# A change to a kernel

A Trainium2 kernel in raw Bass. Each change is traced through the code before it is run; then its result is given, and at the end why.

## The kernel

This version passes the check below. Parts that the changes do not touch are left out, as marked.

~~~python
from contextlib import ExitStack
import concourse.bass as bass
from concourse import mybir
TOK, H, R, RANK, B = 1024, 512, 16, 16, 8
P = 128
KT = H // P
FC, FF = 11, 14
CH = 512
CR = 1376 - (FC - 1) * P
NC, NF = FC - 1, FF
G1, G2 = NC, NC + NF
S1, S2 = G1 - 2, G1 + NF - 4
KS = 96
# ... lines 14 to 20 stand in the diff
X11, X21, X22, XT1, XT2, XT3, XT4 = range(7)
# ... lines 22 to 32 stand in the diff
    ctx = ExitStack()
    with ctx:
        def sb(name, shape, dt, where=ctx):
            return where.enter_context(nc.sbuf_tensor(name, shape, dt))
        def sem(name):
            return ctx.enter_context(nc.semaphore(name))
        def v32(ap):
            return ap.bitcast(f32)
        ones = sb("ones", [P, P], f32r)
        mask = sb("mask", [P, CH], f32)
# ... lines 43 to 45 left out
        idx = sb("idx", [1, B], i32)
        xs = sb("xs", [P, 7, 2, 2, CH], f32r)
        wraw = sb("wraw", [P, 2, 4, 256], f32)
        wsum = sb("wsum", [P, 4, 256], f32)
        ws = sb("ws", [P, 2, 7, 2, 256], f32r)
        with ExitStack() as way:
            tadd = sb("tadd", [64, CH], f32, way)
            tsum = sb("tsum", [64, CH], f32, way)
            bdr = sb("bdr", [64, 2, H], f32, way)
        with ExitStack() as way:
            sb("skip_t", [P, 2, CH], f32, way)
            rt = sb("rt", [P, 2, CH], f32, way)
        with ExitStack() as way:
            xres = sb("xres", [P, 4, CH], f32, way)
        mu = sb("mu", [P, 2, 2, CH], f32)
        with ExitStack() as way:
            traw = sb("traw", [64, 4, 256], f32, way)
        wdr = sb("wdr", [P, 2, H], f32)
        with ExitStack() as way:
            raw0 = sb("bgu_raw0", [P, 4, CHUNK[0]], f32, way)
            stk0 = sb("stack0", [P, 4, CHUNK[0]], f32r, way)
# ... lines 67 to 73 left out
        vs = sb("vs", [P, KF, 4, 2, 256], f32r)
        with ExitStack() as way:
            sb("skip_0c", [P, TOK], f32, way)
            xa0 = sb("xa0", [P, KT, CH], f32, way)
            xa1 = sb("xa1", [P, KT, CH], f32, way)
# ... lines 79 to 85 stand in the diff
            xsum_f = sb("xsum_f", [P, 4, 2, CH], f32, way)
            sb("skip_6", [P, 3, TOK], f32, way)
            nx1 = sb("nx1", [P, KT, CH], f32, way)
            nx0 = sb("nx0", [P, KT, CH], f32, way)
            sqr = sb("sqr", [P, 2, CH], f32, way)
        with ExitStack() as way:
            sb("skip_11", [P, 11, TOK], f32, way)
            ad_raw = sb("ad_raw", [P, B, FC * RANK], f32, way)
        act = sb("act", [P, FF, TOK], f32)
# ... lines 95 to 103 stand in the diff
        N_BANK = [bank[0], bank[3]]
        DA_BANK, DB_BANK, DG_BANK = [bank[3], bank[7]], [bank[0], bank[2]], [bank[5], bank[1]]
        xa, nx = [xa0, xa1], [nx0, nx1]
# ... lines 107 to 115 stand in the diff
        vraw = wdr[:, :, :].rearrange("p a n -> p (a n)").rearrange("p (c m) -> p c m", m=256)
        jraw = wraw[:, :, :, :].rearrange("p a b n -> p (a b) n")
# ... lines 118 to 122 left out
        def act_at(f, t):
            return act[:, f, t * CH:(t + 1) * CH]
# ... lines 125 to 145 left out
        def w_of(g):
            return g + 2 if g < S1 else g + 4
        def unit_act(n):
            i, t = UNITS[n]
# ... lines 150 to 159 stand in the diff
        s_ad_ld, s_bd_ld = sem("ad_loaded"), sem("bd_loaded")
# ... lines 161 to 169 stand in the diff
        s_wsum = sem("w_sums")
        s_wahi, s_wbhi, s_walo, s_wblo = sem("w_blocks_hi"), sem("w_sums_hi"), sem("w_blocks_lo"), sem("w_sums_lo")
        s_q1, s_g, s_p4, s_p6, s_q2, s_p3, s_p7, s_l22 = (sem(n) for n in (
            "q1_done", "g_done", "p4_done", "p6_done", "q2_done", "p3_done", "p7_done", "l22_done"))
        s_ca, s_cm, s_cu = sem("q1_copied"), sem("g_copied"), sem("u2_copied")
        s_c11, s_c21 = [sem("c11_silu"), sem("c11_act")], [sem("c21_silu"), sem("c21_act")]
        s_s12, s_s22 = sem("c12_silu"), sem("c22_silu")
        s_c12, s_b22, s_l22r = sem("c12_summed"), sem("c22_summed"), sem("c22_with_lora")
# ... lines 178 to 186 left out
        s_ug, s_uu, s_us, s_um = sem("unit_gate"), sem("unit_up"), sem("unit_silu"), sem("unit_act")
        s_z, s_pre, s_res = sem("last_product"), sem("residual_with_copy"), sem("residual_added")
        s_v_ld, s_vsum, s_vhi, s_vlo = sem("v_loaded"), sem("v_sums"), sem("v_hi"), sem("v_lo")
        s_j_ld, s_jhi, s_jlo = sem("j_loaded"), sem("j_hi"), sem("j_lo")
        s_dsum, s_dca, s_dcm, s_dcu = sem("down_sums"), sem("down_q1_copied"), sem("down_g_copied"), sem("down_u2_copied")
        XC = {n: i + 1 for i, n in enumerate(("a0", "a1", "b0", "b1", "12", "22", "t1", "t2", "t3", "t4"))}
        XF = {n: i + 1 for i, n in enumerate(("11", "21", "12", "22", "t1", "t2", "t3", "t4"))}
        T_SLOT = (XT1, XT2, XT3, XT4)
        block = ctx.enter_context(nc.Block())
# ... lines 196 to 205 stand in the diff
                    sp.wait_ge(s_tlo, 2)
                if n >= 2:
                    sp.wait_ge(s_wdlo, n - 1)
                sp.dma_start(wdr[:, n % 2, :], wd_in[n]).then_inc(s_wd_ld[n % 2], 16)
            def load_stack(c):
# ... lines 211 to 213 left out
                for b in range(B):
                    row = RANK * (b % 2)
                    sp.dma_start(raw[c % 2][row:row + RANK, b // 2, 0:CHUNK[c]],
                                 bgu_in[ds(which[b], 1), :, first:first + CHUNK[c]].rearrange("o r m -> (o r) m")
                                 ).then_inc(s_raw_ld[c % 2], 16)
# ... lines 219 to 235 stand in the diff
            load_w(3)
            sp.dma_start(lnw[:, :], lnw_in[:, :]).then_inc(s_lnw, 16)
            load_w(4)
# ... lines 239 to 245 stand in the diff
            load_w(6)
            load_stack(4)
# ... lines 248 to 265 left out
            def load_v(k):
                if k >= 1:
                    sp.wait_ge(s_vlo, k)
                sp.dma_start(vraw, vs_in[k].rearrange("p (a m) -> p a m", a=4)).then_inc(s_v_ld, 16)
            load_v(0)
            for g in range(S1, S2 - 2):
                load_w(w_of(g + 2))
                if g > S1 and (g - S1) % 2 == 0:
                    load_v((g - S1) // 2)
# ... lines 275 to 282 stand in the diff
                if j == 0:
                    sp.wait_ge(s_c22f, S2 // 2)
                    sp.wait_ge(s_c12f, S2 // 2)
                    for h in range(4):
                        sp.dma_start(xres[:, h, :], xT_in[1, :, h, :]).then_inc(s_xr_ld[h], 16)
# ... lines 288 to 300 left out
            for h in range(3):
                sp.wait_ge(s_out[h], 32)
# ... lines 303 to 311 stand in the diff
                                    pattern=[[-RANK, 4], [0, P]], channel_multiplier=1).then_inc(s_mask, 1)
# ... lines 313 to 318 stand in the diff
            nc.gpsimd.memset(v32(tneg[KS:P, :, :]), 0.0).then_inc(s_pad, 1)
            pool.wait_ge(s_p4, S1)
            for t in range(2):
                nc.gpsimd.memset(v32(bd[t][KS:P, :, :]), 0.0).then_inc(s_pad_d, 1)
                nc.gpsimd.memset(v32(td[t][KS:P, :]), 0.0).then_inc(s_pad_d, 1)
        @block.scalar
        def _(a):
# ... lines 326 to 336 stand in the diff
                w_free(j)
# ... lines 338 to 344 stand in the diff
                    a.wait_ge(s_wsum, 3 * g + 3)
                    copy(ws[:, j % 2, 3:7, 0, :], wsum[:, :, :]).then_inc(s_wbhi, 1)
            def ca(j):
# ... lines 348 to 355 stand in the diff
            def cm(j):
# ... lines 357 to 361 left out
                copy(mu[:, j % 2, 0, :], G_BANK[j % 2][:, :]).then_inc(s_cm, 1)
# ... lines 363 to 369 left out
            def silu(out_ap, in_ap, scale=1.0):
                return nc.scalar.activation(out_ap, in_ap, ACT.Silu, scale=scale)
# ... lines 372 to 388 left out
            def stack_hi(c, t):
                if t == 0:
                    a.wait_ge(s_raw_ld[c % 2], 16 * B * (c // 2 + 1))
                    if c == 2:
                        a.wait_ge(s_uu, 4)
                    elif c >= 3:
                        a.wait_ge(s_p4, 2 * c - 4)
                part = (slice(2 * t, 2 * t + 2), slice(0, CHUNK[c]))
                copy(stk[c % 2][0:32, part[0], part[1]], raw[c % 2][0:32, part[0], part[1]]).then_inc(s_stkhi, 1)
                copy(stk[c % 2][64:KS, part[0], part[1]], raw[c % 2][0:32, part[0], part[1]]).then_inc(s_stkhi, 1)
            def unit_silu(n):
# ... lines 400 to 406 stand in the diff
                copy(flat[32:64, :], raw).then_inc(s_thi, 1)
            def t_neg():
                a.wait_ge(s_tlo, 1)
# ... lines 410 to 416 stand in the diff
                    a.wait_ge(s_stklo, 2 * len(CHUNK))
                elif n == 3:
                    a.wait_ge(s_p4, S1)
                copy(wdc[:, n, 0, :], wdr[:, n % 2, :]).then_inc(s_wdhi, 1)
            def hi_v(k):
                a.wait_ge(s_vsum, 4 * k + 4)
                copy(vs[:, k, :, 0, :], vraw).then_inc(s_vhi, 1)
            def hi_j(n):
# ... lines 425 to 430 left out
                copy(ws[:, j % 2, k, 0, :], jraw[:, k, :]).then_inc(s_jhi, 1)
            def act_c_ready(eng, u):
# ... lines 433 to 440 stand in the diff
                    eng.wait_ge((s_c21[1], s_c22f)[t], n // 2)
# ... lines 442 to 449 left out
            def hi_down(i):
# ... lines 451 to 463 left out
                copy(slot_f(i, 0), down_op(i)).then_inc(s_ahi, 1)
            def copy_q1():
                a.wait_ge(s_use, product_end(0))
                for i in range(2):
                    copy(DB_BANK[i][:, :], DA_BANK[i][:, :]).then_inc(s_dca, 1)
            def copy_g():
                a.wait_ge(s_use, product_end(1))
                a.wait_ge(s_wblo, G2)
                for i in range(2):
                    copy(dm5[:, i, :], DG_BANK[i][:, :]).then_inc(s_dcm, 1)
            def copy_u2():
                a.wait_ge(s_use, product_end(2))
                a.wait_ge(s_vlo, KF)
                for i in range(2):
                    copy(du2[:, i, :], DB_BANK[i][:, :]).then_inc(s_dcu, 1)
            def hi_ad():
                a.wait_ge(s_ad_ld, 16 * B)
# ... lines 481 to 492 left out
            def td_add(t):
                a.wait_ge(s_t, t + 1)
                for q in range(2):
                    half = slice(256 * q, 256 * q + 256)
# ... lines 497 to 507 left out
            def square(m):
# ... lines 509 to 516 left out
                to = third if (t, h) == (1, 2) else sqr[:, min(h, 1), :]
# ... lines 518 to 524 left out
            def rsqrt(t):
# ... lines 526 to 531 left out
                nc.scalar.activation(rt[:, 1, :], N_BANK[t][:, :], ACT.Abs_reciprocal_sqrt, bias=eps[:, 0:1], scale=1.0 / H
# ... lines 533 to 581 stand in the diff
            def group(j, last):
# ... lines 583 to 692 left out
            nc.scalar.dma_start(out[0, :, 3, 256:CH], xres_0(3)[:, 256:CH]).then_inc(s_out[3], 16)
        @block.vector
        def _(v):
            def sub(out_ap, raw, part):
# ... lines 697 to 706 stand in the diff
                v.wait_ge(s_wsum, 3 * g + 1)
                nc.vector.tensor_tensor(wsum[:, 2, :], wsum[:, 1, :], raw_w[:, 1, :], ALU.add).then_inc(s_wsum, 1)
# ... lines 709 to 719 stand in the diff
            def c12(j):
# ... lines 721 to 723 left out
                to = part if j % 2 == 0 else u2
                nc.vector.tensor_tensor(to, u2, G_BANK[j % 2][:, :], ALU.add).then_inc(s_c12, 1)
# ... lines 726 to 729 left out
            def c22_sum(j):
# ... lines 731 to 733 left out
                to = part if j % 2 == 0 else m5
# ... lines 735 to 762 left out
            def stack_lo(c, t):
                v.wait_ge(s_stkhi, 4 * c + 2 * t + 2)
                part = (slice(2 * t, 2 * t + 2), slice(0, CHUNK[c]))
                sub(stk[c % 2][32:64, part[0], part[1]], raw[c % 2][0:32, part[0], part[1]],
                    stk[c % 2][0:32, part[0], part[1]]).then_inc(s_stklo, 1)
            def unit_mul(n):
                v.wait_ge(s_us, n + 1)
# ... lines 770 to 790 stand in the diff
            def sums_v(k):
                v.wait_ge(s_v_ld, 16 * (k + 1))
                for q, (to, more) in enumerate(((3, 0), (0, 1), (1, 3), (2, 1))):
                    if q >= 1:
                        v.wait_ge(s_vsum, 4 * k + q)
                    nc.vector.tensor_tensor(vraw[:, to, :], vraw[:, to, :], vraw[:, more, :], ALU.add).then_inc(s_vsum, 1)
# ... lines 797 to 850 left out
            def td_sum(t):
# ... lines 852 to 855 left out
                for q in range(2):
                    rows, half = slice(32 * q, 32 * q + 32), slice(256 * q, 256 * q + 256)
                    nc.vector.tensor_tensor(tadd[rows, half], tadd[rows, half], T_BANK[t][rows, half], ALU.add
                                            ).then_inc(s_tsum, 1)
                for q in range(2):
                    rows, half = slice(32 * q, 32 * q + 32), slice(256 * q, 256 * q + 256)
# ... lines 862 to 868 left out
            def add_square(t, h):
# ... lines 870 to 876 left out
                more = third if (t, h) == (1, 2) else sqr[:, 1, :]
# ... lines 878 to 915 left out
            def x_sum(ph, i):
                x0, x1, s = (xa0, xa1, xsum_c) if ph == 0 else (nx0, nx1, xsum_f)
                if i == 0:
                    nc.vector.tensor_tensor(s[:, 0], x0[:, 0:2, :], x1[:, 0:2, :], ALU.subtract).then_inc(s_xsum[ph], 1)
                else:
                    v.wait_ge(s_xsum[ph], min(i, 2))
                    half = (x1[:, 2:4, :], x0[:, 0:2, :], x0[:, 2:4, :])[i - 1]
                    nc.vector.scalar_tensor_tensor(s[:, i], s[:, min(i - 1, 1)], -1.0, half, ALU.mult, ALU.subtract
                                                   ).then_inc(s_xsum[ph], 1)
            def lo_t(ph, i):
                lo_x(ph, (XC, XF)[ph][f"t{i + 1}"], xs[:, T_SLOT[i], 1], (xsum_c, xsum_f)[ph][:, i], xs[:, T_SLOT[i], 0])
# ... lines 927 to 980 stand in the diff
                    c22_sum(j - 1)
# ... lines 982 to 1129 left out
        def _(pe):
            mm = nc.tensor.matmul
            def product(z, j, w, c, start):
                for k in range(2):
                    for s, r in PASSES:
                        ins = mm(z[:, :], ws[:, j % 2, w, s, k * P:(k + 1) * P], xs[:, c, r, k, :],
                                 start=(start and k == 0 and s == 0 and r == 0), stop=(k == 1 and s == 1),
                                 skip_group_check=True)
                return ins
            def lora(z, c, cols, g, t, neg=False, alone=False):
                t_op = tneg[:, g, :] if neg else tgu[:, t, g, :]
                m = cols.stop - cols.start
                for q in range(2):
                    half = slice(256 * q, 256 * q + 256)
                    ins = mm(z[0:m, half], stk[c % 2][:, 2 * t + q, cols], t_op[:, half],
                             start=(alone and q == 0), stop=(q == 1), skip_group_check=True)
                return ins
            def group_lora(z, j, i, t, neg=False, alone=False):
# ... lines 1148 to 1168 stand in the diff
            def p4(j):
                pe.wait_ge(s_b22, j + 1)
                if j in (0, S1):
                    pe.wait_ge(s_xlo[j // S1], (XC, XF)[j // S1]["t4"])
# ... lines 1173 to 1191 left out
            def group_loras(j):
                pe.wait_ge(s_stklo, 2 * (1 + j // 2) + 2)
                group_lora(A_BANK[j % 2], j, 0, 0).then_inc(s_q2, 1)
                group_lora(G_BANK[j % 2], j, 0, 1).then_inc(s_p3, 1)
                if j >= 1:
# ... lines 1197 to 1203 stand in the diff
                if j in (0, S1):
                    pe.wait_ge(s_xlo[j // S1], (XC, XF)[j // S1]["t3"])
                product(B_BANK[j % 2], j, WS3, XT3, False).then_inc(s_p7, 1)
# ... lines 1207 to 1217 left out
            def x_op(k, t, part):
                return xs[:, ((X11, X12), (X21, X22))[k // 2][t], part, k % 2, :]
            def conv(z, j, i, t, ks=range(KT)):
                for k in ks:
                    if k == 2 and (j, i, t) == (G1, 0, 1):
                        pe.wait_ge(s_xlo[1], XF["22"])
                    w = ((W11, W12), (W21, W22))[i][k // 2]
                    for s, r in PASSES:
                        ins = mm(z[:, :], ws[:, j % 2, w, s, (k % 2) * P:(k % 2) * P + P], x_op(k, t, r),
                                 start=(k == 0 and s == 0 and r == 0), stop=(k == KT - 1 and s == 1), skip_group_check=True)
                return ins
            def unit_lora(n, g):
                i, t = UNITS[n]
                first = 256 + 256 * g + P * i
                return lora(UNIT_BANK[n][g], 0, slice(first, first + P), g, t)
            pe.wait_ge(s_warm, 1)
# ... lines 1234 to 1291 stand in the diff
                for s, r in PASSES:
                    ins = mm(z[:, :], wd[:, s, h * P:(h + 1) * P], x[r],
# ... lines 1294 to 1306 left out
            def lora_c(t, h):
                for q in range(2):
                    half = slice(256 * q, 256 * q + 256)
# ... lines 1310 to 1388 left out
            close(1)
# ... lines 1390 to 1397 stand in the diff
            sum_squares(1, 0)
            sum_squares(1, 1)
            conv(UNIT_BANK[4][0], G1, 0, 0, range(3, KT)).then_inc(s_ug, 1)
            conv(UNIT_BANK[4][1], G1 + 1, 0, 0).then_inc(s_uu, 1)
            pe.wait_ge(s_tsum, 4)
            conv(UNIT_BANK[5][0], G1, 1, 0).then_inc(s_ug, 1)
# ... lines 1404 to 1412 left out
            def down_item(i, tiles=range(2)):
                p, k = i // KF, i % KF
                for h in tiles:
                    for s, r in PASSES:
                        ins = mm(DOWN[p][3][h][:, :], down_w(i, s)[:, h * P:(h + 1) * P], slot_f(i, r),
                                 start=(p < 2 and k == 0 and s == 0 and r == 0), stop=(k == KF - 1 and s == 1),
                                 skip_group_check=True)
# ... lines 1420 to 1452 left out
def kernel(**inputs):
# ... lines 1454 to 1464 left out
    def groups(gate, up, apart):
        return np.stack([pairs(gate, apart), pairs(up, apart)], 1).reshape(2 * apart, P, 4 * 256)
    seq_b = [(0, 10), (1, 10)] + [(g, p + 5 * i) for p in range(5) for g in range(2) for i in range(2)]
    x = arr("x").reshape(TOK, H)
    wg, wu = arr("L0_cond_W_gate"), arr("L0_cond_W_up")
    short = np.stack([wg[NC * P:], wu[NC * P:]])
# ... lines 1471 to 1478 left out
    feeds = {
# ... lines 1480 to 1486 stand in the diff
        "vj_in": np.stack([blocks[b].transpose(1, 0, 2) for b in ((0, 0), (0, 1), (1, 1))]).reshape(3, P, KF * 256),
        "agu_in": a_gu.reshape(2, R, RANK, KT, P).transpose(1, 4, 0, 3, 2).reshape(R, P, 2 * KT * RANK),
# ... lines 1489 to 1501 left out
~~~

## The check

Each version is built for the chip and then run in the instruction-level simulator with its race detector on. The run must end, and the outputs must be finite and agree with the reference within bounds. A version can fail by a data race, a semaphore race, a deadlock, NaN or inf, wrong values, a read of memory that it has not written, or a refusal by the build. The simulator fills memory that was never written with NaN and refuses most reads of bytes that still belong to an earlier tile.

## Change 1, to the kernel above

~~~diff
--- before.py
+++ after.py
@@ -14,7 +14,7 @@
 CHUNK = (768, 512, 512, 512, 512)
 NORM_EPS = 1e-5
 LORA_SCALE = 0.5
-WARM = 8
+WARM = 10
 ORDER_C = [0, 5, 1, 6, 2, 7, 3, 8, 4, 9, 10]
 KF = FF // 2
 J_AT = (0, 3, 5)
@@ -22,11 +22,11 @@
 X12 = XT4
 W11, W12, W22, WS3, WS1, WS2, WS4 = range(7)
 W21 = WS3
-UNITS = ((0, 0), (0, 1), (1, 0), (1, 1), (0, 0), (1, 0), (0, 1), (1, 1))
+UNITS = ((0, 0), (1, 0), (0, 1), (1, 1)) * 2
 PASSES = ((0, 0), (0, 1), (1, 0))
 RING_C = (XT1, XT2, X22, XT3, XT4)
 RING_F = (X11, XT1, XT2, X21, X22, XT3, XT4)
-def build(nc, xT_in, idx_in, wsh_in, wgu_in, wd_in, vs_in, vj_in, agu_in, bgu_in, ad_in, bd_in, lnw_in, out):
+def build(nc, xT_in, idx_in, wsh_in, w0_in, wgu_in, wd_in, vs_in, vj_in, agu_in, bgu_in, ad_in, bd_in, lnw_in, out):
     f32, f32r, i32 = mybir.dt.float32, mybir.dt.float32r, mybir.dt.int32
     ALU, ACT = mybir.AluOpType, mybir.ActivationFunctionType
     ds = bass.ds
@@ -79,7 +79,7 @@
             sb("skip_5", [P, TOK], f32, way)
             xsum_c = sb("xsum_c", [P, 4, 2, CH], f32, way)
             sb("skip_10", [P, TOK], f32, way)
-            ag = sb("ag", [P, 2, 2, KT, P], f32r, way)
+            sb("skip_11c", [P, 2 * TOK], f32, way)
             agu_raw = sb("agu_raw", [P, B, 2, KT, RANK], f32, way)
         with ExitStack() as way:
             sb("skip_0", [P, 2, TOK], f32, way)
@@ -95,9 +95,8 @@
         bank = [ctx.enter_context(nc.psum_tensor(f"bank{i}", [P, CH], f32)) for i in range(8)]
         A_BANK, B_BANK, G_BANK = [bank[0], bank[1]], [bank[2], bank[4]], [bank[5], bank[6]]
         L_BANK = bank[7]
-        SHORT_BANK = [[bank[5], bank[6]], [bank[7], bank[4]]]
-        TA_BANK = [bank[3], bank[1]]
-        UNIT_BANK = [(bank[0], bank[2]), (bank[3], bank[1]), (bank[5], bank[6]), (bank[7], bank[4]),
+        SHORT_BANK = [[bank[0], bank[5]], [bank[3], bank[1]]]
+        UNIT_BANK = [(bank[3], bank[1]), (bank[6], bank[4]), (bank[2], bank[7]), (bank[6], bank[4]),
                      (bank[0], bank[2]), (bank[1], bank[4]), (bank[5], bank[7]), (bank[6], bank[3])]
         Y_BANK = [[bank[0], bank[1], bank[2], bank[3]], [bank[4], bank[5], bank[6], bank[7]]]
         T_BANK = [bank[7], bank[1]]
@@ -107,9 +106,15 @@
         raw, stk = [raw0, raw1], [stk0, stk1]
         wsh_raw = xsum_c[:, 0, :, :].rearrange("p a b -> p (a b)")[:, 0:2 * KT * CR].rearrange(
             "p (k g m) -> p k g m", g=2, k=KT)
-        wsh = xs[:, XT1, :, :, :].rearrange("p s k n -> p (s k n)").rearrange(
-            "p (s k g m) -> p s k g m", s=2, g=2, k=KT)
-        wsh_pad = xs[:, XT1, :, :, :].rearrange("p s k n -> p (s k n)").rearrange("p (x m) -> p x m", m=P)[:, :, CR:P]
+        vs_flat = vs[:, :, :, :, :].rearrange("p k f s m -> p (k f s m)")
+        w0 = vs_flat[:, 0:2 * KT * 4 * P].rearrange("p (s k g i m) -> p s k g i m", s=2, k=KT, g=2, i=2)
+        w0_raw = wraw[:, :, :, :].rearrange("p a b n -> p (a b n)").rearrange("p (k g i m) -> p k g i m", k=KT, g=2, i=2)
+        wsh = vs_flat[:, 2 * KT * 4 * P:4 * KT * 4 * P].rearrange("p (s k g q m) -> p s k g q m", s=2, k=KT, g=2, q=2)
+        wsh_w = [wsh[:, s].rearrange("p k g q m -> p (k g) q m")[:, :, :, 0:CR] for s in range(2)]
+        raw_kg = wsh_raw.rearrange("p k g m -> p (k g) m").unsqueeze(2).to_broadcast([P, 2 * KT, 2, CR])
+        def lora_a(s, b):
+            at = CR + RANK * (b % 2)
+            return wsh[:, s, :, :, b % 4 // 2, at:at + RANK].rearrange("p k g r -> p g k r")
         ws_flat = [ws[:, t, :, :, :].rearrange("p c s m -> p (c s m)") for t in range(2)]
         bd = [flat[:, 4 * CH:6 * CH].rearrange("p (q n) -> p q n", q=2) for flat in ws_flat]
         td = [flat[:, 6 * CH:7 * CH] for flat in ws_flat]
@@ -150,10 +155,10 @@
             return act_at((0, 5, 0, 7)[i + 2 * (n // 4)], t)
         s_idx, s_lnw, s_lnws, s_mask, s_warm = sem("idx_loaded"), sem("lnw_loaded"), sem("lnw_scaled"), sem("mask_made"), sem("warm_made")
         s_maskr = sem("mask_repeated")
-        s_wsh_pad, s_pad, s_pad_d = sem("short_w_padding_zero"), sem("padding_zero"), sem("down_lora_padding_zero")
+        s_act_pad, s_pad, s_pad_d = sem("short_act_padding_zero"), sem("padding_zero"), sem("down_lora_padding_zero")
         s_table = sem("table_touched")
         s_x0_ld, s_x1_ld = [sem(f"x_half_0_loaded_{k}") for k in range(3)], [sem(f"x_half_1_loaded_{k}") for k in range(2)]
-        s_wsh_ld, s_agu_ld = [sem("short_w_loaded_0"), sem("short_w_loaded_1")], sem("agu_loaded")
+        s_w0_ld, s_wsh_ld, s_agu_ld = [sem(f"first_w_loaded_{k}") for k in range(KT)], sem("short_w_loaded"), sem("agu_loaded")
         s_w_ld = [sem("w_loaded_even"), sem("w_loaded_odd")]
         s_raw_ld = [sem("bgu_loaded_0"), sem("bgu_loaded_1")]
         s_wd_ld = [sem("wd_loaded_even"), sem("wd_loaded_odd")]
@@ -161,9 +166,10 @@
         s_xr_ld = [sem(f"xres_loaded_{i}") for i in range(4)]
         s_x0r_ld = [sem(f"xres_0_loaded_{i}") for i in range(4)]
         s_out = [sem(f"out_stored_{i}") for i in range(4)]
-        s_wsh_hi0, s_wsh_hi, s_wsh_lo, s_short = sem("short_w_hi_0"), sem("short_w_hi"), sem("short_w_lo"), sem("short_projected")
+        s_w0hi0, s_w0hi, s_w0lo = sem("first_w_hi_0"), sem("first_w_hi"), sem("first_w_lo")
+        s_wsh_hi, s_wsh_lo, s_short = sem("short_w_hi"), sem("short_w_lo"), sem("short_projected")
         s_xhi, s_xlo, s_xsum = ([sem(f"x_{w}_{ph}") for ph in "cf"] for w in ("hi", "lo", "sum"))
-        s_agu_hi, s_agu_lo, s_ta = sem("agu_hi"), sem("agu_lo"), sem("t_projected")
+        s_agu_hi, s_agu_lo = sem("agu_hi"), sem("agu_lo")
         s_stkhi, s_stklo = sem("stack_hi"), sem("stack_lo")
         s_tm, s_thi, s_tlo, s_tneg = sem("t_masked"), sem("t_hi"), sem("t_lo"), sem("t_negated")
         s_shl, s_shs, s_shm = sem("short_with_lora"), sem("short_silu"), sem("short_act")
@@ -196,10 +202,12 @@
         @block.sync
         def _(sp):
             def load_w(j):
-                if j >= 2:
-                    sp.wait_ge(s_walo, j - 1)
-                    sp.wait_ge(s_wblo, j - 1)
-                sp.dma_start(wraw[:, j % 2, :, :], wgu_in[j].rearrange("p (a m) -> p a m", a=4)
+                if j < 4:
+                    sp.wait_ge(s_w0lo, (2, 4)[j - 2])
+                else:
+                    sp.wait_ge(s_walo, j - 3)
+                    sp.wait_ge(s_wblo, j - 3)
+                sp.dma_start(wraw[:, j % 2, :, :], wgu_in[j - 2].rearrange("p (a m) -> p a m", a=4)
                              ).then_inc(s_w_ld[j % 2], 16)
             def load_wd(n):
                 if n == 0:
@@ -219,17 +227,14 @@
             sp.dma_start(xa0[:, 0, :], xT_in[0, :, 0, :]).then_inc(s_x0_ld[0], 16)
             sp.dma_start(xa0[:, 1, :], xT_in[0, :, 1, :]).then_inc(s_x0_ld[1], 16)
             sp.dma_start(xa0[:, 2:4, :], xT_in[0, :, 2:4, :]).then_inc(s_x0_ld[2], 16)
-            sp.dma_start(idx[:, :], idx_in[:, :]).then_inc(s_idx, 16)
-            for k in range(2):
-                sp.dma_start(xa1[:, 2 * k:2 * k + 2, :], xT_in[1, :, 2 * k:2 * k + 2, :]).then_inc(s_x1_ld[k], 16)
-            load_w(0)
-            load_w(1)
             sp.wait_ge(s_idx, 16)
             which = []
             for b in range(B):
                 which.append(sp.value_load(idx[0:1, b:b + 1], min_val=0, max_val=R - 1))
                 sp.dma_start(agu_raw[:, b], agu_in[ds(which[b], 1)].rearrange(
                     "o p (g k r) -> (o p) g k r", g=2, k=KT)).then_inc(s_agu_ld, 16)
+            for k in range(2):
+                sp.dma_start(xa1[:, 2 * k:2 * k + 2, :], xT_in[1, :, 2 * k:2 * k + 2, :]).then_inc(s_x1_ld[k], 16)
             load_stack(0)
             load_w(2)
             load_stack(1)
@@ -239,7 +244,7 @@
             load_stack(2)
             load_w(5)
             load_stack(3)
-            sp.wait_ge(s_ta, 2)
+            sp.wait_ge(s_agu_lo, B)
             for b in range(B):
                 sp.dma_start(ad_raw[:, b, :], ad_in[ds(which[b], 1)].rearrange("o p f -> (o p) f")
                              ).then_inc(s_ad_ld, 16)
@@ -275,8 +280,8 @@
             load_v(KF - 2)
             for j in range(3):
                 if j == 0:
-                    sp.wait_ge(s_walo, G2)
-                    sp.wait_ge(s_wblo, G2)
+                    sp.wait_ge(s_walo, G2 - 2)
+                    sp.wait_ge(s_wblo, G2 - 2)
                 else:
                     sp.wait_ge(s_jlo, KF * j)
                 sp.dma_start(jraw[:, 0:KF, :], vj_in[j].rearrange("p (k m) -> p k m", k=KF)).then_inc(s_j_ld, 16)
@@ -303,9 +308,7 @@
             sp.wait_ge(s_out[3], 48)
         @block.gpsimd
         def _(pool):
-            nc.gpsimd.memset(v32(wsh_pad), 0.0).then_inc(s_wsh_pad, 1)
             m = mask[0:64, :].rearrange("p (b n) -> p b n", b=4)
-            pool.wait_ge(s_wsh_pad, 1)
             nc.gpsimd.memset(mask[0:64, :], LORA_SCALE).then_inc(s_mask, 1)
             pool.wait_ge(s_mask, 1)
             nc.gpsimd.affine_select(out=m, in_=m, compare_op=ALU.is_ge, fill=0.0, base=0,
@@ -313,6 +316,8 @@
             pool.wait_ge(s_mask, 2)
             nc.gpsimd.affine_select(out=m, in_=m, compare_op=ALU.is_ge, fill=0.0, base=RANK - 1,
                                     pattern=[[RANK, 4], [0, P]], channel_multiplier=-1).then_inc(s_mask, 1)
+            pool.wait_ge(s_w0hi0, 1)
+            nc.gpsimd.memset(act[CR:P, FC - 1, :], 0.0).then_inc(s_act_pad, 1)
             nc.gpsimd.memset(v32(tgu[KS:P, :, :, :]), 0.0).then_inc(s_pad, 1)
             nc.gpsimd.memset(v32(stk0[KS:P, :, :]), 0.0).then_inc(s_pad, 1)
             nc.gpsimd.memset(v32(stk1[KS:P, :, :]), 0.0).then_inc(s_pad, 1)
@@ -326,11 +331,11 @@
             def copy(out_ap, in_ap, scale=1.0):
                 return nc.scalar.activation(out_ap, in_ap, ACT.Copy, scale=scale)
             def w_free(j):
-                a.wait_ge(s_w_ld[j % 2], 16 * (j // 2 + 1))
-                if j in (2, G1 + 2):
-                    a.wait_ge(s_ug, 4 if j < G1 else 8)
-                elif j in (3, G1 + 3):
-                    a.wait_ge(s_uu, 4 if j < G1 else 8)
+                a.wait_ge(s_w_ld[j % 2], 16 * (j // 2))
+                if j == G1 + 2:
+                    a.wait_ge(s_ug, 8)
+                elif j == G1 + 3:
+                    a.wait_ge(s_uu, 8)
                 elif j >= 4:
                     a.wait_ge(s_p4, j - 3 if j < G1 + 4 else j - 5)
             def hi_a(j):
@@ -338,7 +343,7 @@
                 copy(ws[:, j % 2, 0:3, 0, :], wraw[:, j % 2, 1:4, :]).then_inc(s_wahi, 1)
             def hi_b(j):
                 w_free(j)
-                if j in (0, 1, G1, G1 + 1):
+                if j in (G1, G1 + 1):
                     copy(ws[:, j % 2, W21, 0, :], wraw[:, j % 2, 0, :]).then_inc(s_wbhi, 1)
                 else:
                     g = j - 2 if j < G1 else j - 4
@@ -348,8 +353,10 @@
                 a.wait_ge(s_q1, j + 1)
                 if j >= 2:
                     a.wait_ge(s_c21[j % 2], j // 2)
-                if j in (0, S1):
-                    a.wait_ge(s_um, 1 if j == 0 else 5)
+                if j == 0:
+                    a.wait_ge(s_us, 3)
+                elif j == S1:
+                    a.wait_ge(s_um, 5)
                 elif j in (1, S1 + 1):
                     a.wait_ge(s_um, 4 if j == 1 else 6)
                 copy(B_BANK[j % 2][:, :], A_BANK[j % 2][:, :]).then_inc(s_ca, 1)
@@ -400,7 +407,7 @@
                 a.wait_ge(s_ug, n + 1)
                 silu(unit_act(n), UNIT_BANK[n][0][:, :]).then_inc(s_us, 1)
             def t_hi(t):
-                a.wait_ge(s_tm, 4 * t + 4)
+                a.wait_ge(s_tm, 2 * t + 2)
                 flat = tgu[:, t, :, :].rearrange("p g n -> p (g n)")
                 raw = traw[32 * t:32 * t + 32, :, :].rearrange("p a n -> p (a n)")
                 copy(flat[0:32, :], raw).then_inc(s_thi, 1)
@@ -410,7 +417,7 @@
                 copy(tneg[0:KS, :, :], v32(tgu[0:KS, 0, :, :]), -1.0).then_inc(s_tneg, 1)
             def short_silu(t):
                 a.wait_ge(s_shl, t + 1)
-                silu(act_at(10, t), SHORT_BANK[t][0][:, :]).then_inc(s_shs, 1)
+                silu(act_at(10, t)[0:CR, :], SHORT_BANK[t][0][0:CR, :]).then_inc(s_shs, 1)
             def hi_wd(n):
                 a.wait_ge(s_wd_ld[n % 2], 16 * (n // 2 + 1))
                 if n == 0:
@@ -433,8 +440,9 @@
                 t, n = u // 11, u % 11
                 if n == 10:
                     eng.wait_ge(s_shm, t + 1)
+                    eng.wait_ge(s_act_pad, 1)
                 elif n < 2:
-                    eng.wait_ge(s_um, 1 + t + 2 * n)
+                    eng.wait_ge(s_um, 1 + 2 * t + n)
                 elif n % 2 == 0:
                     eng.wait_ge((s_c11[1], s_c12f)[t], n // 2)
                 else:
@@ -533,49 +541,58 @@
                                      ).then_inc(s_rs, 1)
             def hi_x(ph, c, raw):
                 copy(xs[:, c, 0, :, :], raw).then_inc(s_xhi[ph], 1)
-            nc.scalar.dma_start(wsh_raw[:, 0], wsh_in[:, 0]).then_inc(s_wsh_ld[0], 16)
+            def load_w0(k):
+                nc.scalar.dma_start(w0_raw[:, k], w0_in[k].rearrange("p (g i m) -> p g i m", g=2, i=2)).then_inc(s_w0_ld[k], 16)
+            def hi_agu(b):
+                copy(lora_a(0, b), agu_raw[:, b]).then_inc(s_agu_hi, 1)
+            load_w0(0)
+            nc.scalar.dma_start(idx[:, :], idx_in[:, :]).then_inc(s_idx, 16)
             a.wait_ge(s_warm, 2)
             silu(stat[:, 1:2], stat[:, 0:1]).then_inc(s_table, 1)
-            nc.scalar.dma_start(wsh_raw[:, 1:KT], wsh_in[:, 1:KT]).then_inc(s_wsh_ld[1], 16)
+            for k in range(1, KT):
+                load_w0(k)
+            nc.scalar.dma_start(wsh_raw, wsh_in).then_inc(s_wsh_ld, 16)
             for k in range(KT):
+                if k >= 1:
+                    a.wait_ge(s_w0_ld[k], 16)
+                    copy(w0[:, 0, k], w0_raw[:, k]).then_inc(s_w0hi, 1)
                 if k < 3:
                     a.wait_ge(s_x0_ld[k], 16)
                 copy(xs[:, (X11, X21)[k // 2], 0, k % 2, :], xa0[:, k, :]).then_inc(s_xhi[0], 1)
-                if k == 0:
-                    a.wait_ge(s_wsh_ld[1], 16)
-                    copy(wsh[:, 0, 1:KT, :, 0:CR], wsh_raw[:, 1:KT]).then_inc(s_wsh_hi, 1)
+            a.wait_ge(s_wsh_ld, 16)
+            for q in range(2):
+                copy(wsh_w[0][:, :, q, :], raw_kg[:, :, q, :]).then_inc(s_wsh_hi, 1)
+            a.wait_ge(s_agu_ld, 16 * B)
+            for b in range(4):
+                hi_agu(b)
             a.wait_ge(s_x1_ld[0], 16)
             hi_x(0, X12, xa1[:, 0:2, :])
             a.wait_ge(s_x1_ld[1], 16)
             hi_x(0, X22, xa1[:, 2:4, :])
-            hi_a(0)
-            hi_b(0)
-            a.wait_ge(s_agu_ld, 16 * B)
-            for b in range(B):
-                to = ag[:, b // 4, 0, :, :].rearrange("p k (g b r) -> p g k b r", g=2, b=4)
-                copy(to[:, :, :, b % 4, :], agu_raw[:, b]).then_inc(s_agu_hi, 1)
-            hi_a(1)
-            hi_b(1)
             stack_hi(0, 0)
+            a.wait_ge(s_xsum[0], 1)
+            hi_x(0, T_SLOT[0], xsum_c[:, 0])
+            a.wait_ge(s_short, 1)
+            for b in range(4, B):
+                hi_agu(b)
             t_hi(0)
-            stack_hi(0, 1)
-            t_hi(1)
-            a.wait_ge(s_short, 2)
-            for i in range(3):
-                a.wait_ge(s_xsum[0], i + 1)
-                hi_x(0, T_SLOT[i], xsum_c[:, i])
-                if i == 1:
-                    short_silu(0)
-                    short_silu(1)
+            a.wait_ge(s_xsum[0], 2)
+            hi_x(0, T_SLOT[1], xsum_c[:, 1])
             unit_silu(0)
             unit_silu(1)
+            short_silu(0)
+            stack_hi(0, 1)
+            hi_a(2)
             t_neg()
+            hi_b(2)
+            t_hi(1)
             stack_hi(1, 0)
+            a.wait_ge(s_xsum[0], 3)
+            hi_x(0, T_SLOT[2], xsum_c[:, 2])
             unit_silu(2)
+            unit_silu(3)
+            short_silu(1)
             stack_hi(1, 1)
-            unit_silu(3)
-            hi_a(2)
-            hi_b(2)
             a.wait_ge(s_xsum[0], 4)
             a.wait_ge(s_uu, 4)
             hi_x(0, XT4, xsum_c[:, 3])
@@ -697,10 +714,10 @@
                 return nc.vector.tensor_tensor(out_ap, raw, v32(part), ALU.subtract)
             def sums(j):
                 g = j - 2 if j < G1 else j - 4
-                v.wait_ge(s_w_ld[j % 2], 16 * (j // 2 + 1))
+                v.wait_ge(s_w_ld[j % 2], 16 * (j // 2))
                 if g >= 1:
-                    v.wait_ge(s_wbhi, w_of(g - 1) + 1)
-                    v.wait_ge(s_wblo, w_of(g - 1) + 1)
+                    v.wait_ge(s_wbhi, w_of(g - 1) - 1)
+                    v.wait_ge(s_wblo, w_of(g - 1) - 1)
                 raw_w = wraw[:, j % 2, :, :]
                 nc.vector.tensor_tensor(wsum[:, 0:2, :], raw_w[:, 1::2, :], raw_w[:, 0:1, :].to_broadcast([P, 2, 256]),
                                         ALU.add).then_inc(s_wsum, 1)
@@ -709,11 +726,11 @@
                 v.wait_ge(s_wsum, 3 * g + 2)
                 nc.vector.tensor_tensor(wsum[:, 3, :], wsum[:, 2, :], raw_w[:, 2, :], ALU.add).then_inc(s_wsum, 1)
             def lo_a(j):
-                v.wait_ge(s_wahi, j + 1)
+                v.wait_ge(s_wahi, j - 1)
                 sub(ws[:, j % 2, 0:3, 1, :], wraw[:, j % 2, 1:4, :], ws[:, j % 2, 0:3, 0, :]).then_inc(s_walo, 1)
             def lo_b(j):
-                v.wait_ge(s_wbhi, j + 1)
-                if j in (0, 1, G1, G1 + 1):
+                v.wait_ge(s_wbhi, j - 1)
+                if j in (G1, G1 + 1):
                     sub(ws[:, j % 2, W21, 1, :], wraw[:, j % 2, 0, :], ws[:, j % 2, W21, 0, :]).then_inc(s_wblo, 1)
                 else:
                     sub(ws[:, j % 2, 3:7, 1, :], wsum[:, :, :], ws[:, j % 2, 3:7, 0, :]).then_inc(s_wblo, 1)
@@ -770,21 +787,21 @@
                 v.wait_ge(s_uu, n + 1)
                 nc.vector.tensor_tensor(unit_act(n), unit_act(n), UNIT_BANK[n][1][:, :], ALU.mult).then_inc(s_um, 1)
             def t_mask(t):
-                v.wait_ge(s_ta, t + 1)
+                v.wait_ge(s_short, t + 1)
+                more = mask[96:P, 256:CH].unsqueeze(1).to_broadcast([32, 2, 256])
                 for g in range(2):
-                    for q in range(2):
-                        rows, cols = slice(64 * g + 32 * q, 64 * g + 32 * q + 32), slice(256 * q, 256 * q + 256)
-                        nc.vector.tensor_tensor(traw[32 * t:32 * t + 32, 2 * g + q, :], TA_BANK[t][rows, cols], mask[rows, cols], ALU.mult
-                                                ).then_inc(s_tm, 1)
+                    nc.vector.tensor_tensor(traw[32 * t:32 * t + 32, 2 * g:2 * g + 2, :],
+                                            SHORT_BANK[t][g][96:P, :].rearrange("p (q n) -> p q n", q=2), more, ALU.mult
+                                            ).then_inc(s_tm, 1)
             def t_lo(t):
                 v.wait_ge(s_thi, 2 * t + 2)
-                v.wait_ge(s_tm, 4 * t + 4)
+                v.wait_ge(s_tm, 2 * t + 2)
                 flat = tgu[:, t, :, :].rearrange("p g n -> p (g n)")
                 sub(flat[64:KS, :], traw[32 * t:32 * t + 32, :, :].rearrange("p a n -> p (a n)"), flat[32 * t:32 * t + 32, :]).then_inc(s_tlo, 1)
             def short_act(t):
                 v.wait_ge(s_shs, t + 1)
-                part = act_at(10, t)
-                nc.vector.tensor_tensor(part, part, SHORT_BANK[t][1][:, :], ALU.mult).then_inc(s_shm, 1)
+                part = act_at(10, t)[0:CR, :]
+                nc.vector.tensor_tensor(part, part, SHORT_BANK[t][1][0:CR, :], ALU.mult).then_inc(s_shm, 1)
             def lo_wd(n):
                 v.wait_ge(s_wdhi, n + 1)
                 sub(wdc[:, n, 1, :], wdr[:, n % 2, :], wdc[:, n, 0, :]).then_inc(s_wdlo, 1)
@@ -927,54 +944,56 @@
             nc.vector.memset(v32(ones[:, :]), 1.0).then_inc(s_warm, 1)
             nc.vector.memset(stat[:, :], 0.0).then_inc(s_warm, 1)
             nc.vector.memset(eps[:, :], NORM_EPS).then_inc(s_warm, 1)
-            v.wait_ge(s_wsh_ld[0], 16)
-            nc.vector.tensor_copy(wsh[:, 0, 0, :, 0:CR], wsh_raw[:, 0]).then_inc(s_wsh_hi0, 1)
-            v.wait_ge(s_wsh_hi0, 1)
-            sub(wsh[:, 1, 0, :, 0:CR], wsh_raw[:, 0], wsh[:, 0, 0, :, 0:CR]).then_inc(s_wsh_lo, 1)
+            def lo_agu(b):
+                v.wait_ge(s_agu_hi, b + 1)
+                sub(lora_a(1, b), agu_raw[:, b], lora_a(0, b)).then_inc(s_agu_lo, 1)
+            v.wait_ge(s_w0_ld[0], 16)
+            nc.vector.tensor_copy(w0[:, 0, 0], w0_raw[:, 0]).then_inc(s_w0hi0, 1)
             for k in range(KT):
+                if k == 0:
+                    v.wait_ge(s_w0hi0, 1)
+                else:
+                    v.wait_ge(s_w0hi, k)
+                sub(w0[:, 1, k], w0_raw[:, k], w0[:, 0, k]).then_inc(s_w0lo, 1)
                 c = (X11, X21)[k // 2]
                 lo_x(0, k + 1, xs[:, c, 1, k % 2, :], xa0[:, k, :], xs[:, c, 0, k % 2, :])
-                if k == 0:
-                    v.wait_ge(s_wsh_hi, 1)
-                    sub(wsh[:, 1, 1:KT, :, 0:CR], wsh_raw[:, 1:KT], wsh[:, 0, 1:KT, :, 0:CR]).then_inc(s_wsh_lo, 1)
+            for q in range(2):
+                v.wait_ge(s_wsh_hi, q + 1)
+                sub(wsh_w[1][:, :, q, :], raw_kg[:, :, q, :], wsh_w[0][:, :, q, :]).then_inc(s_wsh_lo, 1)
+            for b in range(4):
+                lo_agu(b)
             lo_x(0, XC["12"], xs[:, X12, 1], xa1[:, 0:2, :], xs[:, X12, 0])
+            v.wait_ge(s_mask, 3)
+            nc.vector.tensor_copy(mask[96:P, 256:CH], mask[32:64, 256:CH]).then_inc(s_maskr, 1)
             lo_x(0, XC["22"], xs[:, X22, 1], xa1[:, 2:4, :], xs[:, X22, 0])
-            lo_a(0)
-            lo_b(0)
-            v.wait_ge(s_mask, 3)
-            nc.vector.tensor_copy(mask[64:P, :], mask[0:64, :]).then_inc(s_maskr, 1)
-            for b in range(B):
-                v.wait_ge(s_agu_hi, b + 1)
-                hl = [ag[:, b // 4, s, :, :].rearrange("p k (g b r) -> p g k b r", g=2, b=4)[:, :, :, b % 4, :] for s in range(2)]
-                sub(hl[1], agu_raw[:, b], hl[0]).then_inc(s_agu_lo, 1)
-            lo_a(1)
-            lo_b(1)
             v.wait_ge(s_wsh_lo, 2)
             x_sum(0, 0)
+            stack_lo(0, 0)
+            x_sum(0, 1)
             v.wait_ge(s_maskr, 1)
             t_mask(0)
-            x_sum(0, 1)
-            t_mask(1)
+            for b in range(4, B):
+                lo_agu(b)
+            lo_t(0, 0)
             t_lo(0)
-            stack_lo(0, 0)
-            stack_lo(0, 1)
-            t_lo(1)
-            lo_t(0, 0)
-            x_sum(0, 2)
             lo_t(0, 1)
-            short_act(0)
-            short_act(1)
-            lo_t(0, 2)
-            x_sum(0, 3)
             unit_mul(0)
             unit_mul(1)
+            short_act(0)
             sums(2)
+            x_sum(0, 2)
+            stack_lo(0, 1)
+            lo_a(2)
+            t_mask(1)
+            lo_b(2)
+            t_lo(1)
+            lo_t(0, 2)
             stack_lo(1, 0)
-            stack_lo(1, 1)
-            lo_a(2)
-            lo_b(2)
             unit_mul(2)
             unit_mul(3)
+            short_act(1)
+            stack_lo(1, 1)
+            x_sum(0, 3)
             lo_t(0, 3)
             def group(j, first, last):
                 if j > first:
@@ -1148,21 +1167,25 @@
                 first = 256 * (j % 2) + P * i
                 return lora(z, 1 + j // 2, slice(first, first + P), j % 2, t, neg, alone)
             def q1(j):
-                pe.wait_ge(s_walo, w_of(j) + 1)
+                pe.wait_ge(s_walo, w_of(j) - 1)
                 if j >= 2:
                     pe.wait_ge(s_c11[j % 2], j // 2)
-                if j in (0, S1):
-                    pe.wait_ge(s_us, 1 if j == 0 else 5)
-                elif j in (1, S1 + 1):
-                    pe.wait_ge(s_um, 2 if j == 1 else 6)
+                if j == 0:
+                    pe.wait_ge(s_shs, 1)
+                elif j == 1:
+                    pe.wait_ge(s_shm, 2)
+                elif j == S1:
+                    pe.wait_ge(s_us, 5)
+                elif j == S1 + 1:
+                    pe.wait_ge(s_um, 6)
                 product(A_BANK[j % 2], j, W11, X11, True).then_inc(s_q1, 1)
             def g_prod(j):
-                pe.wait_ge(s_wblo, w_of(j) + 1)
+                pe.wait_ge(s_wblo, w_of(j) - 1)
                 if j in (0, S1):
                     pe.wait_ge(s_xlo[j // S1], (XC, XF)[j // S1]["t1"])
-                    pe.wait_ge(s_us, 3 if j == 0 else 7)
+                    pe.wait_ge(*((s_shm, 1) if j == 0 else (s_us, 7)))
                 elif j in (1, S1 + 1):
-                    pe.wait_ge(*((s_um, 3) if j == 1 else (s_us, 8)))
+                    pe.wait_ge(s_us, 4 if j == 1 else 8)
                 if j >= 2:
                     pe.wait_ge(s_c12, j - 1)
                 product(G_BANK[j % 2], j, WS1, XT1, True).then_inc(s_g, 1)
@@ -1197,7 +1220,7 @@
                     pe.wait_ge(s_l22r, j)
                 else:
                     pe.wait_ge(s_tneg, 1)
-                    pe.wait_ge(s_us, 4)
+                    pe.wait_ge(s_um, 3)
                 group_lora(L_BANK, j, 1, 1, alone=True).then_inc(s_l22, 1)
             def p7(j):
                 pe.wait_ge(s_cu, j + 1)
@@ -1234,58 +1257,65 @@
             for i in range(WARM):
                 mm(B_BANK[i % 2][:, :].rearrange("p (k n) -> p k n", k=KT), ones[:, :],
                    ones[:, :].unsqueeze(1).to_broadcast([P, KT, P]), start=True, stop=True)
-            pe.wait_ge(s_wsh_pad, 1)
-            for t in range(2):
+            def first_units():
                 for k in range(KT):
-                    if t == 0:
-                        pe.wait_ge(s_xhi[0], k + 1)
-                        if k < 2:
-                            pe.wait_ge(s_wsh_lo, k + 1)
-                    elif k % 2 == 0:
-                        pe.wait_ge(s_xhi[0], XC["12"] + k // 2)
+                    if k == 0:
+                        pe.wait_ge(s_w0hi0, 1)
+                    else:
+                        pe.wait_ge(s_w0hi, k)
+                    pe.wait_ge(s_xhi[0], k + 1)
                     for s, r in ((0, 0), (1, 0), (0, 1)):
+                        if s == 1:
+                            pe.wait_ge(s_w0lo, k + 1)
                         if r == 1:
-                            if t == 0:
-                                pe.wait_ge(s_xlo[0], k + 1)
-                            elif k % 2 == 0:
-                                pe.wait_ge(s_xlo[0], XC["12"] + k // 2)
-                        for g in range(2):
-                            ins = mm(SHORT_BANK[t][g][:, :], wsh[:, s, k, g, :], x_op(k, t, r),
-                                     start=(k == 0 and s == 0 and r == 0), stop=(k == KT - 1 and r == 1), skip_group_check=True)
-                ins.then_inc(s_short, 1)
-            for t in range(2):
-                pe.wait_ge(s_agu_lo, B)
+                            pe.wait_ge(s_xlo[0], k + 1)
+                        for i in range(2):
+                            for g in range(2):
+                                mm(UNIT_BANK[i][g][:, :], w0[:, s, k, g, i, :], x_op(k, 0, r),
+                                   start=(k == 0 and s == 0 and r == 0), stop=(k == KT - 1 and r == 1), skip_group_check=True)
+            def conv_0(n, g):
+                for k in range(KT):
+                    if k % 2 == 0:
+                        pe.wait_ge(s_xlo[0], XC["12"] + k // 2)
+                    for s, r in PASSES:
+                        mm(UNIT_BANK[n][g][:, :], w0[:, s, k, g, UNITS[n][0], :], x_op(k, 1, r),
+                           start=(k == 0 and s == 0 and r == 0), stop=(k == KT - 1 and s == 1), skip_group_check=True)
+            def short(t):
                 for k in range(KT):
                     for s, r in PASSES:
-                        ins = mm(TA_BANK[t][:, :], ag[:, t, s, k, :], x_op(k, t, r),
-                                 start=(k == 0 and s == 0 and r == 0), stop=(k == KT - 1 and s == 1))
-                ins.then_inc(s_ta, 1)
-            pe.wait_ge(s_walo, 1)
-            conv(UNIT_BANK[0][0], 0, 0, 0)
-            pe.wait_ge(s_walo, 2)
-            conv(UNIT_BANK[0][1], 1, 0, 0)
-            pe.wait_ge(s_tm, 8)
-            conv(UNIT_BANK[1][0], 0, 0, 1)
-            conv(UNIT_BANK[1][1], 1, 0, 1)
-            pe.wait_ge(s_pad, 4)
-            for t in range(2):
+                        for g in range(2):
+                            for q in range(2):
+                                half = slice(256 * q, 256 * q + 256)
+                                ins = mm(SHORT_BANK[t][g][:, half], wsh[:, s, k, g, q, :], x_op(k, t, r)[:, half],
+                                         start=(k == 0 and s == 0 and r == 0 and q == 0), stop=(k == KT - 1 and s == 1 and q == 1),
+                                         skip_group_check=True)
+                ins.then_inc(s_short, 1)
+            def first_loras(t):
                 pe.wait_ge(s_tlo, t + 1)
                 pe.wait_ge(s_stklo, t + 1)
+                for n in range(2 * t, 2 * t + 2):
+                    unit_lora(n, 0).then_inc(s_ug, 1)
+                    unit_lora(n, 1).then_inc(s_uu, 1)
                 for g in range(2):
                     ins = lora(SHORT_BANK[t][g], 0, slice(g * P, g * P + P), g, t)
                 ins.then_inc(s_shl, 1)
-            for n in range(2):
-                unit_lora(n, 0).then_inc(s_ug, 1)
-                unit_lora(n, 1).then_inc(s_uu, 1)
-            pe.wait_ge(s_wblo, 2)
-            for n in range(2, 4):
-                pe.wait_ge(s_shs, n - 1)
-                conv(UNIT_BANK[n][0], 0, 1, n - 2)
-                unit_lora(n, 0).then_inc(s_ug, 1)
-            for n in range(2, 4):
-                pe.wait_ge(s_shm, n - 1)
-                conv(UNIT_BANK[n][1], 1, 1, n - 2)
-                unit_lora(n, 1).then_inc(s_uu, 1)
+            first_units()
+            pe.wait_ge(s_wsh_lo, 2)
+            pe.wait_ge(s_agu_lo, 4)
+            short(0)
+            conv_0(2, 0)
+            conv_0(2, 1)
+            pe.wait_ge(s_pad, 4)
+            first_loras(0)
+            pe.wait_ge(s_us, 1)
+            pe.wait_ge(s_um, 1)
+            pe.wait_ge(s_agu_lo, B)
+            short(1)
+            pe.wait_ge(s_us, 2)
+            pe.wait_ge(s_um, 2)
+            conv_0(3, 0)
+            conv_0(3, 1)
+            first_loras(1)
             for j in range(S1):
                 group(j, 0)
             def down(z, wd, x, h, start):
@@ -1390,8 +1420,8 @@
             close(2)
             rest(3)
             close(3)
-            pe.wait_ge(s_walo, G1 + 2)
-            pe.wait_ge(s_wblo, G1 + 2)
+            pe.wait_ge(s_walo, G1)
+            pe.wait_ge(s_wblo, G1)
             pe.wait_ge(s_xlo[1], XF["21"])
             pe.wait_ge(s_var, 1)
             conv(UNIT_BANK[4][0], G1, 0, 0, range(3))
@@ -1480,7 +1510,9 @@
         "xT_in": x.T.reshape(KT, P, 2, CH).transpose(2, 1, 0, 3),
         "idx_in": arr("itok_B_2_6").reshape(1, B),
         "wsh_in": short.reshape(2, CR, KT, P).transpose(3, 2, 0, 1),
-        "wgu_in": np.concatenate([groups(wg[:NC * P], wu[:NC * P], NC // 2),
+        "w0_in": np.stack([[w[f * P:f * P + P] for f in (0, NC // 2)] for w in (wg, wu)]).reshape(
+            2, 2, P, KT, P).transpose(3, 4, 0, 1, 2).reshape(KT, P, 4 * P),
+        "wgu_in": np.concatenate([groups(wg[:NC * P], wu[:NC * P], NC // 2)[2:],
                                   groups(arr("L0_ffn_gate_w"), arr("L0_ffn_up_w"), NF // 2)], 0),
         "wd_in": wd_c,
         "vs_in": np.stack([blocks[b] for b in ((1, 0), (0, 0), (0, 1), (1, 1))], 2).reshape(KF, P, 4 * 256),
~~~

### Trace

1. Hunks in order.
- Constants: `WARM` 10; `UNITS` reordered; `w0_in` added to `build`.
- Tiles: `ag` becomes `skip_11c`; `w0` and `wsh` become views of `vs`; `w0_raw` is a view of `wraw`; `wsh_w`, `raw_kg` and `lora_a` are new.
- Banks: `SHORT_BANK` and `UNIT_BANK[0:4]` move; `TA_BANK` goes.
- Semaphores: `s_act_pad`, four `s_w0_ld`, `s_w0hi0`, `s_w0hi`, `s_w0lo` come; `s_ta`, `s_wsh_hi0`, `s_wsh_pad` and one of the two `s_wsh_ld` go.
- Sync: `load_w` starts at j=2, its thresholds fall by two; `idx` moves to the ACT queue; ad load waits on `s_agu_lo`; the jraw wait becomes `G2 - 2`.
- Pool: `wsh_pad` memset goes, `act[CR:P, FC - 1, :]` memset comes.
- Scalar: `w_free`, `hi_b`, `ca`, `t_hi`, `short_silu`, `act_c_ready`, opening sequence.
- Vector: `sums`, `lo_a`, `lo_b`, `t_mask`, `t_lo`, `short_act`, opening sequence.
- PE: `q1`, `g_prod`, the l22 wait, opening sequence, the `G1` waits.
- Host: `w0_in`; `wgu_in` loses its first two rows.

2. Space. `skip_11c` is 2 x 1024 floats; `ag` was 2 x 2 x 4 x 128 = 2048. `agu_raw` stays in act's row 13. `vs` holds 7 x 4 x 2 x 256 = 14336 floats; `w0` and `wsh` take 4096 each. `xsum_c[:, 0]` has 1024 floats for the raw 2 x 4 x 96 = 768. Everything fits.

3. Does `wraw` get overwritten while `w0_raw` is live? Each k takes 512 floats, so k=0,1 fill slot 0 and k=2,3 fill slot 1. `load_w(2)` waits for `s_w0lo` 2 and `load_w(3)` for 4. Each subtraction waits for its hi copy first. Closed by `sp.wait_ge(s_w0lo, (2, 4)[j - 2])`.

4. Is all of `wsh` written before `short(0)`? CR = 96. Columns 0 to 95 come through `wsh_w` for q=0,1; columns 96 to 127 from `lora_a` with b=0..3 (q=0 for b=0,1; q=1 for b=2,3). PE waits `s_wsh_lo` 2 and `s_agu_lo` 4. For t=1, `hi_agu(4..7)` runs on ACT after `a.wait_ge(s_short, 1)`, and `short(1)` waits `s_agu_lo` 8. `hi_v` later overwrites `vs`, but ACT has already passed `a.wait_ge(s_uu, 4)`, which follows the last `conv_0` on PE. Closed.

5. Accumulation in `short`: two 256-column groups share a bank, and only q=0 of the first pass has start. The Trainium skill's PSUM page says first_mm clears bits over the whole bank and a later matmul without it overwrites where the bit is clear. So q=1 overwrites first, then both add. Correct.

6. Mask. `mask[p, 128b + n]` is 0.5 where p//16 = b. Copying `mask[32:64, 256:CH]` to partitions 96 to 127 puts 0.5 at n in 0..127 for rows 96 to 111 and n in 128..255 for rows 112 to 127. Those rows are the b%2 blocks, so `t_mask` selects properly; its inputs are one PSUM and one SBUF operand, both at partition 96. `s_tm` rises by 2 per t, matching `2 * t + 2`.

7. Banks. Units 0 and 1 use (3,1) and (6,4); `short(0)` uses (0,5); unit 2 uses (2,7); `short(1)` reuses (3,1) after `s_us` 1 and `s_um` 1; unit 3 reuses (6,4) after `s_us` 2 and `s_um` 2. Then `q1(0)` on bank 0 waits `s_shs` 1, `g_prod(0)` on bank 5 waits `s_shm` 1, `q1(1)` on bank 1 waits `s_shm` 2, `g_prod(1)` on bank 6 waits `s_us` 4, l22 on bank 7 waits `s_um` 3, `ca(0)` into bank 2 follows `s_us` 3, and `ca(1)` into bank 4 waits `s_um` 4. Every reuse is covered.

8. Does the opening sequence lock up? PE's `first_loras(0)` needs `s_tlo` 1, which needs DVE `t_mask(0)`, ACT `hi_agu(4..7)` and `t_hi(0)`; these need `s_short` 1, already issued. ACT `hi_b(2)` needs `s_wsum` 3, from DVE `sums(2)`, behind `short_act(0)`, which needs `short_silu(0)`, earlier on ACT. DVE `t_mask(1)` needs `short(1)`, whose waits are `s_us` 1, `s_um` 1 and `s_agu_lo` 8, all before it on their engines. ACT's wait for `s_xsum` 4 follows `short_silu(1)` and `stack_hi(1, 1)`, which DVE needs before `x_sum(0, 3)`. No cycle.

9. Row 10 padding: memset of partitions 96 to 127 increments `s_act_pad`, and `act_c_ready` waits for it at n == 10. Silu and multiply touch only `[0:CR]`. Unit order for `s_um` is `1 + 2 * t + n`, matching the new `UNITS`.

10. Host. `w0_in` becomes (k, p, g, i, m), as the load reads it. `wgu_in` has 8 + 14 = 22 rows; the last load is w_of(19) = 23, row 21. In bounds. Whether `dma_start(wsh_raw, wsh_in)` accepts an unsliced input depends on how inputs are wrapped, which is not printed.

11. Weight counters. `lo_a` and `lo_b` formerly ran for j = 0..23, 24 increments each. Now the opening drops j = 0 and 1. The new waits agree: `lo_b(j)` waits `s_wbhi` j - 1, `sums(3)` waits w_of(0) - 1 = 1, `q1(0)` waits 1, PE before unit 4 waits `G1` = 10 (j = 2..11). The first increment is j=2 and the last possible is j=23, so `s_wblo` ends at 22. The sync wait was lowered to `G2 - 2` = 22 to match.

12. Are all absolute thresholds lowered? `copy_g` still reads `a.wait_ge(s_wblo, G2)`, and no hunk touches it. G2 = NC + NF = 10 + 14 = 24. Could another instruction supply two more increments? In the printed code only `lo_b` raises `s_wblo`; the j blocks use `s_jlo` and v blocks `s_vlo`. Before the change at most 24 groups existed, which equals the threshold exactly. After it, 22 is the ceiling.

13. Consequence. `copy_g` produces `s_dcm` and copies the DG banks to `dm5`. Its call is in left-out lines, but it is the only printed producer of `s_dcm` for the down product. ACT reaches it after product 1 of the last down projection and waits for 24 for ever, so the remaining ACT work, including the output DMA at the end of its stream, never issues and the run cannot end.

14. Weighing. The early data paths and bank reuses close, with the reuse of `vs` for weights the riskiest of them and covered by `s_uu` 4. The unreduced `s_wblo` threshold is certain on every schedule. The unsliced `wsh_in` is only a small build doubt. The forecast is a hang at `copy_g`.

Verdict before the run: it deadlocks (chance of passing: 4 in 100).

### Result

The version failed with a data race.

~~~text
RaceCondition: Single-core race (core 0)
WRITE(vs) without proper synchronization with prior op WRITE(stack0) which is Pool instruction #11, but this WRITE is only synchronized with Pool instructions through #4.
Prior Instruction I-606 :  PL Memset out=[dt.float32@stack0_set+294912:[[3072, 32], [1, 3072]]] mode=Const constant=0  update:S[padding_zero]++1
Current Instruction I-1551 : DVE TensorTensor wait:S[first_w_hi]>=2 out=[dt.float32r@vs_set+3072:[[14336, 128], [1, 512]]] in=[dt.float32@wraw_set+1024:[[2048, 128], [1, 512]], dt.float32@vs_set+1024:[[14336, 128], [1, 512]]] op=AluOpType.subtract  update:S[first_w_lo]++1
~~~

## Why change 1 failed

Another version passed the same check. Against the failing version (the hunks that bear on the fault; 5 others are left out):

~~~diff
--- before.py
+++ after.py
@@ -57,6 +57,8 @@
             rt = sb("rt", [P, 2, CH], f32, way)
         with ExitStack() as way:
             xres = sb("xres", [P, 4, CH], f32, way)
+        with ExitStack() as way:
+            wsh_lo = sb("short_w_lo", [P, KT * 2 * 2 * P], f32r, way)
         mu = sb("mu", [P, 2, 2, CH], f32)
         with ExitStack() as way:
             traw = sb("traw", [64, 4, 256], f32, way)
@@ -79,7 +81,8 @@
             sb("skip_5", [P, TOK], f32, way)
             xsum_c = sb("xsum_c", [P, 4, 2, CH], f32, way)
             sb("skip_10", [P, TOK], f32, way)
-            sb("skip_11c", [P, 2 * TOK], f32, way)
+            w0_3 = sb("first_w_3", [P, 2, 4 * P], f32r, way)
+            sb("skip_12c", [P, TOK], f32, way)
             agu_raw = sb("agu_raw", [P, B, 2, KT, RANK], f32, way)
         with ExitStack() as way:
             sb("skip_0", [P, 2, TOK], f32, way)
@@ -106,15 +109,19 @@
         raw, stk = [raw0, raw1], [stk0, stk1]
         wsh_raw = xsum_c[:, 0, :, :].rearrange("p a b -> p (a b)")[:, 0:2 * KT * CR].rearrange(
             "p (k g m) -> p k g m", g=2, k=KT)
-        vs_flat = vs[:, :, :, :, :].rearrange("p k f s m -> p (k f s m)")
-        w0 = vs_flat[:, 0:2 * KT * 4 * P].rearrange("p (s k g i m) -> p s k g i m", s=2, k=KT, g=2, i=2)
-        w0_raw = wraw[:, :, :, :].rearrange("p a b n -> p (a b n)").rearrange("p (k g i m) -> p k g i m", k=KT, g=2, i=2)
-        wsh = vs_flat[:, 2 * KT * 4 * P:4 * KT * 4 * P].rearrange("p (s k g q m) -> p s k g q m", s=2, k=KT, g=2, q=2)
-        wsh_w = [wsh[:, s].rearrange("p k g q m -> p (k g) q m")[:, :, :, 0:CR] for s in range(2)]
+        w0_flat = ws[:, 1, :, :, :].rearrange("p c s m -> p (c s m)")[:, 0:6 * 4 * P].rearrange("p (k s x) -> p k s x", k=3, s=2)
+        w0_raw = wraw[:, :, :, :].rearrange("p a b n -> p (a b n)").rearrange("p (k x) -> p k x", k=KT)
+        wsh = [part.rearrange("p (k g q m) -> p k g q m", k=KT, g=2, q=2)
+               for part in (xs[:, XT3, :, :, :].rearrange("p s k n -> p (s k n)"), wsh_lo[:, :])]
+        wsh_w = [part.rearrange("p k g q m -> p (k g) q m")[:, :, :, 0:CR] for part in wsh]
         raw_kg = wsh_raw.rearrange("p k g m -> p (k g) m").unsqueeze(2).to_broadcast([P, 2 * KT, 2, CR])
+        def w0(s, k):
+            return w0_flat[:, k, s, :] if k < 3 else w0_3[:, s, :]
+        def w0_tile(s, k, g, i):
+            return w0(s, k)[:, (2 * g + i) * P:(2 * g + i + 1) * P]
         def lora_a(s, b):
             at = CR + RANK * (b % 2)
-            return wsh[:, s, :, :, b % 4 // 2, at:at + RANK].rearrange("p k g r -> p g k r")
+            return wsh[s][:, :, :, b % 4 // 2, at:at + RANK].rearrange("p k g r -> p g k r")
         ws_flat = [ws[:, t, :, :, :].rearrange("p c s m -> p (c s m)") for t in range(2)]
         bd = [flat[:, 4 * CH:6 * CH].rearrange("p (q n) -> p q n", q=2) for flat in ws_flat]
         td = [flat[:, 6 * CH:7 * CH] for flat in ws_flat]
@@ -245,6 +252,7 @@
             load_w(5)
             load_stack(3)
             sp.wait_ge(s_agu_lo, B)
+            sp.wait_ge(s_uu, 4)
             for b in range(B):
                 sp.dma_start(ad_raw[:, b, :], ad_in[ds(which[b], 1)].rearrange("o p f -> (o p) f")
                              ).then_inc(s_ad_ld, 16)
@@ -334,8 +342,8 @@
                 a.wait_ge(s_w_ld[j % 2], 16 * (j // 2))
                 if j == G1 + 2:
                     a.wait_ge(s_ug, 8)
-                elif j == G1 + 3:
-                    a.wait_ge(s_uu, 8)
+                elif j in (3, G1 + 3):
+                    a.wait_ge(s_uu, 4 if j == 3 else 8)
                 elif j >= 4:
                     a.wait_ge(s_p4, j - 3 if j < G1 + 4 else j - 5)
             def hi_a(j):
@@ -476,7 +484,7 @@
                     copy(DB_BANK[i][:, :], DA_BANK[i][:, :]).then_inc(s_dca, 1)
             def copy_g():
                 a.wait_ge(s_use, product_end(1))
-                a.wait_ge(s_wblo, G2)
+                a.wait_ge(s_wblo, G2 - 2)
                 for i in range(2):
                     copy(dm5[:, i, :], DG_BANK[i][:, :]).then_inc(s_dcm, 1)
             def copy_u2():
@@ -587,6 +595,7 @@
             hi_b(2)
             t_hi(1)
             stack_hi(1, 0)
+            a.wait_ge(s_short, 2)
             a.wait_ge(s_xsum[0], 3)
             hi_x(0, T_SLOT[2], xsum_c[:, 2])
             unit_silu(2)
~~~

`vs` is declared after the `way` holding `raw0` and `stk0` has closed. The message shows that it reuses bytes of `stk0`: `vs_set+3072` meets `stack0_set+294912`, partitions 96 to 127 (96 x 3072 = 294912). The new `w0` gives s a stride of 2048 and k a stride of 512, so 3072 is s=1, k=2. That is the DVE `sub(w0[:, 1, k], ...)` waiting on `first_w_hi` 2. With `raw0` filling 0 to 3071 (likely), this is the first write into `stack0`.

Pool's `memset(v32(stk0[KS:P, :, :]), 0.0)` follows no wait on another engine but `s_w0hi0` 1, and the DVE write waits on nothing from that memset. As the message states it, these two writes to the same bytes, by Pool and DVE, need a synchronisation.

No wait could mend this layout. `first_loras(0)` needs `stack_lo(0, 0)`, so, at that offset, rows 0 to 95 of 3072 to 4607 are overwritten, yet PE later reads `w0` s=1, k=2 and 3 in `conv_0(3, 0)`. A chip would compute wrong values too (not run).

The repair cures it. `w0_flat` in `ws`, `w0_3`, the `XT3` slot and `wsh_lo` replace `vs`, with new waits `s_uu` 4 and `s_short` 2. In the kernel before change 1, no printed line wrote `vs` before `hi_v`.

The trace in hindsight. Step 4 went wrong. It asked only who writes `wsh` and whether `hi_v later overwrites vs`, and took the early bytes of `vs` as free. Step 2 likewise said "Everything fits" from the size of `vs`. Neither set the declaration of `vs` against the `way` closed over `raw0` and `stk0`, nor against the early Pool memset and `stack_hi(0, 0)`, which ACT issues before `a.wait_ge(s_short, 1)`. Reuse after a closed `way` was visible in the printed pattern; the message then shows the overlap. Step 14 called the reuse "covered by `s_uu` 4", which orders later ACT writes such as `hi_v`, not the early writes of `w0` against the Pool memset.

Steps 12 and 13 found a real second fault. `lo_b` gives 22 increments and `copy_g` waits for `G2` = 24. The passing version has `a.wait_ge(s_wblo, G2 - 2)`. The race was met first, so the hang is not run, and the ranking failed for want of the earlier fault. Step 10's build doubt about `wsh_in` is answered: the version was built and simulated.

To carry over. When a change gives a tile an earlier use than it had, list every tile whose scope closed before its declaration, and compare their live ranges by byte offset, padding memsets included. Ordering the tile against its own later writers is not enough.
